# A change to a kernel

A Trainium2 kernel in raw Bass. Each change is traced through the code before it is run; then its result is given, and at the end why.

## The inputs

From the reference program:

~~~python
kernel_name = 'mk_gnn_ffn_d1_gnn_r32_15f210'
~~~

The reference program's inputs, by name, type and shape:

~~~text
x: float32 [256, 768]
src: int32 [8192]
dst: int32 [8192]
L0_gnn_W1: float32 [768, 6144]
L0_gnn_a_src1: float32 [8, 768]
L0_gnn_a_dst1: float32 [8, 768]
L0_gnn_b1: float32 [6144]
L0_gnn_W2: float32 [6144, 768]
L0_gnn_a_src2: float32 [1, 768]
L0_gnn_a_dst2: float32 [1, 768]
L0_gnn_b2: float32 [768]
L0_ffn_attn_q: float32 [4, 768, 768]
L0_ffn_attn_k: float32 [4, 768, 768]
L0_ffn_attn_v: float32 [4, 768, 768]
L0_ffn_attn_o: float32 [4, 768, 768]
L0_ffn_ffn_wi: float32 [4, 768, 96]
L0_ffn_ffn_wo: float32 [4, 96, 768]
L0_ffn_ln1: float32 [4, 768]
L0_ffn_ln2: float32 [4, 768]
L0_ffn_ln_f: float32 [768]
L0_ffn_rel_emb: float32 [32, 12]
L0_ffn_gate_w: float32 [2, 768, 8]
L0_ffn_moe_w1: float32 [2, 8, 768, 96]
L0_ffn_moe_w2: float32 [2, 8, 96, 768]
~~~

## The kernel

This version passes the check below. Parts that the changes do not touch are left out, as marked.

~~~python
from contextlib import ExitStack, contextmanager
import numpy as np
import concourse.bass as bass
from concourse import mybir
F32 = mybir.dt.float32
F32R = mybir.dt.float32r
BF16 = mybir.dt.bfloat16
I32 = mybir.dt.int32
ALU = mybir.AluOpType
ACT = mybir.ActivationFunctionType
AX = mybir.AxisListType.X
P = 128
N = 256
NB = N // P
D = 768
KC = D // P
HALF = D // 2
SLAB = KC * HALF
E = 8192
EC = E // P
GH = 8
L = 4
H = 12
DK = 64
F = 96
NE = 8
NBUCKET = 32
RING = 4
GNN_SLABS = 4 * GH
PAIR_SLABS = 24
SLABS = GNN_SLABS + L // 2 * PAIR_SLABS + 2
REL = 2 * N - 1
BW = REL - P + 1
MASKED = -1e30
BIG = 3e38
FIRST_POS = (0, 10)
WI_POS = (8, 18)
WO_POS = (9, 23)
WI_WIDTH = (F, F + NE)
W1_POS, W2_POS = 19, 21
AHEAD = 2
POOL_SPLITS = ((7, 10, 11), (17, 20, 21, 22, 24, 25))
LAST_BANKS = (6, 4, 5)
EXPERT_BANK = (2, 1, 3, 0, 1, 2)
PB = 4
class Chain:
    def __init__(self, eng, sem):
        self.eng, self.sem, self.base, self.n = eng, sem, 0, 0
    def link(self, ins):
        self.n += 1
        ins.then_inc(self.sem, 1)
        self.eng.wait_ge(self.sem, self.base + self.n)
    @contextmanager
    def loop(self, start, end, per):
        first = self.base + self.n
        with self.eng.Fori(start, end) as it:
            self.base, self.n = it * per + (first - start * per), 0
            yield it
            assert self.n == per, (self.n, per)
        self.base, self.n = first + (end - start) * per, 0
def build(nc, x, src, dst, slabs, avec, a2, b1c, b2, ln1c, ln2c, lnf, rel, ident_in,
          iota_in, buckets_in, earlier_in, out):
    with ExitStack() as ctx:
        def sb(name, shape, dt=F32):
            return ctx.enter_context(nc.sbuf_tensor(name, shape, dt))
        def sem(name):
            return ctx.enter_context(nc.semaphore(name))
# ... lines 68 to 70 left out
        act_hi = sb("act_hi", [P, KC, N], F32R)
        act_lo = sb("act_lo", [P, KC, N], F32R)
# ... lines 73 to 85 left out
        earlier = sb("earlier", [P, NE, NE])
        holds = sb("holds", [P, H + 1])
        with ExitStack() as gctx:
            def gsb(name, shape, dt=F32):
                return gctx.enter_context(nc.sbuf_tensor(name, shape, dt))
# ... lines 91 to 149 left out
        bank = [ctx.enter_context(nc.psum_tensor(f"bank{b}", [P, 512], F32)) for b in range(8)]
        dist_dram = nc.dram_tensor("dist_dram", (P, H, REL), F32, kind="Internal").ap()
# ... lines 152 to 172 left out
        act_hi_ready = sem("act_hi_ready")
        act_lo_ready = sem("act_lo_ready")
        vec_ready = sem("vec_ready")
        onehot_ready = sem("onehot_ready")
        onehot_used = sem("onehot_used")
# ... lines 178 to 235 left out
        def slab_shape(pos):
            if pos in WI_POS:
                return P, KC * WI_WIDTH[WI_POS.index(pos)]
            if pos in WO_POS:
                return F, D
            return P, SLAB
        def halves(b):
            return bank[b][:, :].rearrange("p (c n) -> p c n", c=2)
        def turned(c):
            return halves(4 + 2 * (c // 3) + c % 3 // 2)[:, c % 3 % 2, :]
        def cols(half):
            return slice(half * HALF, (half + 1) * HALF)
        def pair_round(it, pos):
            return it * (PAIR_SLABS // RING) + (GNN_SLABS // RING + pos // RING + 1)
        def pair_slab(it, pos):
            return it * PAIR_SLABS + (GNN_SLABS + pos)
# ... lines 252 to 262 left out
            def load_pos(it, pos):
                rows, n = slab_shape(pos)
                r = pos % RING
                sp.wait_ge(lo_ready[r], pair_round(it, pos) - 1)
                sp.dma_start(raw[0:rows, r, 0:n], slabs[pair_slab(it, pos), 0:rows, 0:n])\
                    .then_inc(raw_loaded[r], 16)
# ... lines 269 to 277 left out
        def _(pool):
# ... lines 279 to 284 left out
            def power(n):
                pool.wait_ge(rs_ready, n)
                nc.gpsimd.tensor_tensor(rs_out[:, :], rs_in[:, :], minus_half[:, :], ALU.pow)\
                    .then_inc(rstd_ready, 1)
            def head_vectors(i, source):
                pool.dma_start(av[:, :, :], source.partition_broadcast(P)).then_inc(av_loaded, 16)
            def split(r, hi, rows=P, n=SLAB):
                pool.wait_ge(hi_ready, hi)
                nc.gpsimd.tensor_tensor(w_lo[0:rows, r, 0:n], raw[0:rows, r, 0:n],
                                        w_hi[0:rows, r, 0:n].bitcast(F32), ALU.subtract)\
                    .then_inc(lo_ready[r], 1)
            def split_pos(it, pos):
                split(pos % RING, pair_slab(it, pos + 1), *slab_shape(pos))
            power(1)
            head_vectors(0, avec[0])
            pool.wait_ge(dist_ready, 1)
            pool.dma_start(dist_dram.rearrange("p h r -> h p r"),
                           dist[:, :].unsqueeze(1).to_broadcast([H, P, REL])).then_inc(dist_stored, 16)
            pool.wait_ge(alpha_ready, 1)
            head_vectors(1, avec[1])
            with pool.Fori(2, GH) as i:
                pool.wait_ge(alpha_ready, i)
                head_vectors(i, avec[i])
                split(3, i * 4)
            pool.wait_ge(alpha_ready, GH)
            head_vectors(GH, a2)
            split(3, GH * 4)
            power(2)
            pool.wait_ge(agg2_full, 4)
            pool.wait_ge(dist_stored, 16)
            skew = bass.AP(tensor=dist_dram.tensor, offset=dist_dram.offset + P - 1,
                           ap=[[H * REL - 1, P], [REL, H], [1, BW]])
            pool.dma_start(bias[:, :, :], skew).then_inc(bias_loaded, 16)
            pool.dma_start(lnf_sb[:, :], lnf.partition_broadcast(P)).then_inc(bias_loaded, 16)
            power(3)
            with pool.Fori(0, L // 2) as it:
                for par in range(2):
                    for pos in POOL_SPLITS[par][:2]:
# ... lines 323 to 331 left out
        def _(act):
# ... lines 333 to 336 left out
            act.dma_start(earlier[:, :, :], earlier_in.partition_broadcast(P)).then_inc(small_loaded, 16)
            def split(k, r, rows=P, n=SLAB, first=False):
                act.wait_ge(raw_loaded[r], 16 * (k + 1))
                if not first:
                    act.wait_ge(slab_used, k * 4 + (r - 3))
                nc.scalar.activation(w_hi[0:rows, r, 0:n], raw[0:rows, r, 0:n], ACT.Copy)\
                    .then_inc(hi_ready, 1)
            def split_pos(it, pos):
                split(it * (PAIR_SLABS // 4) + (GNN_SLABS // 4 + pos // 4), pos % 4, *slab_shape(pos))
            def act_high(m, half, weight=None):
                act.wait_ge(nxT_full, m * 2 + (half + 1))
                for c in range(3 * half, 3 * half + 3):
                    if weight is None:
                        ins = nc.scalar.activation(act_hi[:, c, :], turned(c), ACT.Copy)
                    else:
                        ins = nc.scalar.activation(act_hi[:, c, :], turned(c), ACT.Copy, scale=weight(c))
                    ins.then_inc(act_hi_ready, 1)
            def h_copy(i, g, slab, buf, b):
                half, tok = divmod(g, 2)
                if tok == 0:
                    act.wait_ge(h_part, i * 2 + (half + 1))
                else:
                    act.wait_ge(slab_used, slab + (half + 1))
                nc.scalar.activation(h_nat[:, buf, tok, cols(half)], bank[b][:, 0:HALF], ACT.Copy)\
                    .then_inc(h_ready, 1)
            def row_spread(i):
                act.wait_ge(alpha_ready, i + 1)
                nc.scalar.activation(srcrow[:, :, :],
                                     alpha[:, 0, :].unsqueeze(2).to_broadcast([P, NB, P]),
                                     ACT.Copy).then_inc(row_ready, 1)
            def graph_exp(i):
                act.wait_ge(gmax_ready, i + 1)
                for b in range(NB):
                    nc.scalar.activation(z_sb[:, b, :], e_sb[:, b, :], ACT.Exp, scale=-1.0,
                                         bias=gmax[:, b:b + 1]).then_inc(gexp_ready, 1)
            def graph_pT(i):
                act.wait_ge(gpT_full, i + 1)
                nc.scalar.activation(gpT[:, :, :], halves(7), ACT.Copy).then_inc(gpT_ready, 1)
            def elu_bias(i, p, banks=(6, 7, 6)):
                act.wait_ge(agg_full, i * 3 + (p + 1))
                if p == 2:
                    act.wait_ge(elu_ready, i * 3 + 1)
                for c in range(2):
                    col = i * KC + (2 * p + c)
                    nc.scalar.activation(elu_y[:, p % 2, c, :], halves(banks[p])[:, c, :], ACT.Identity,
                                         bias=b1_sb[:, bass.ds(col, 1)]).then_inc(y_ready, 1)
            def elu_exp(i, p):
                act.wait_ge(elu_min_ready, i * 3 + (p + 1))
                nc.scalar.activation(elu_m[:, p % 2], elu_m[:, p % 2], ACT.Exp).then_inc(elu_exp_ready, 1)
            def elu_high(i, p, to=hid_hi):
                act.wait_ge(elu_ready, i * 3 + (p + 1))
                nc.scalar.activation(to[:, 2 * p:2 * p + 2, :], elu_g[:, p % 2], ACT.Copy)\
                    .then_inc(hid_hi_ready, 1)
            def elu_all(i, banks=(6, 7, 6), to=hid_hi, between=None):
                elu_bias(i, 0, banks)
                elu_exp(i, 0)
                elu_bias(i, 1, banks)
                elu_exp(i, 1)
                elu_high(i, 0, to)
                if between is not None:
                    between()
                elu_bias(i, 2, banks)
                elu_exp(i, 2)
                elu_high(i, 1, to)
                elu_high(i, 2, to)
            def squares(m, g):
                half, tok = divmod(g, 2)
                act.wait_ge(res_ready, (m - 1) * 4 + (g + 1))
                nc.scalar.activation(v_nat[:, tok, cols(half)], res[:, tok, cols(half)], ACT.Square,
                                     accum_out=ssq4[:, tok, half:half + 1]).then_inc(sq_ready, 1)
            def norm_begin(m, weight):
                squares(m, 0)
                squares(m, 1)
                act_high(m, 0, weight)
                squares(m, 2)
            def norm_end(m, weight, row=None, between=None):
                squares(m, 3)
                act_high(m, 1, weight)
                if row is not None:
                    act.wait_ge(rstd_ready, m + 2)
                    nc.scalar.activation(spread[:, :, :], rs_out[:, :].unsqueeze(2).to_broadcast([P, NB, P]),
                                         ACT.Copy).then_inc(spread_ready, 1)
                    if between is not None:
                        between()
                    act.wait_ge(row2_full, row)
                    nc.scalar.activation(rms_row[:, :], bank[3][:, 0:N], ACT.Copy).then_inc(rms_row_ready, 1)
            def ln1(ly):
                return lambda c: ln1_sb[:, bass.ds(ly * KC + c, 1)]
            def ln2(ly):
                return lambda c: ln2_sb[:, bass.ds(ly * KC + c, 1)]
            act_high(0, 0)
            act_high(0, 1)
            for r in range(3):
                split(0, r, first=True)
            for g in range(3):
                h_copy(0, g, 0, 0, 4 + g % 2)
            split(0, 3, first=True)
            h_copy(0, 3, 0, 0, 5)
            row_spread(0)
            act.wait_ge(count_full, 1)
            for b in range(NB):
                nc.scalar.activation(count[:, b, :], bank[2 + b][:, 0:N], ACT.Copy).then_inc(count_ready, 1)
            act.wait_ge(dist_full, 1)
            nc.scalar.activation(dist[:, :], bank[0][0:H, 0:REL], ACT.Copy).then_inc(dist_ready, 1)
            split(1, 0)
            for g in range(3):
                h_copy(1, g, 2, 1, 4 + g % 2)
            split(1, 1)
            h_copy(1, 3, 2, 1, 5)
            graph_exp(0)
            graph_pT(0)
            with act.Fori(0, (GH - 2) // 2) as it:
                for u in range(2):
                    i = it * 2 + u
                    row_spread(i + 1)
                    elu_all(i)
                    h_copy(i + 2, 0, i * 4 + 4, u, 4)
                    split(i + 1, 2)
                    h_copy(i + 2, 1, i * 4 + 4, u, 5)
                    split(i + 1, 3)
                    h_copy(i + 2, 2, i * 4 + 4, u, 4)
                    graph_exp(i + 1)
                    h_copy(i + 2, 3, i * 4 + 4, u, 5)
                    split(i + 2, 0)
                    split(i + 2, 1)
                    graph_pT(i + 1)
            row_spread(GH - 1)
            graph_exp(GH - 1)
            elu_all(GH - 2, LAST_BANKS, between=lambda: graph_pT(GH - 1))
            split(GH - 1, 2)
            split(GH - 1, 3)
            elu_all(GH - 1, LAST_BANKS, act_hi)
            split_pos(0, 0)
            split_pos(0, 1)
            for g in range(4):
                h_copy(GH, g, GNN_SLABS - 2, 0, g)
            row_spread(GH)
            graph_exp(GH)
            graph_pT(GH)
            norm_begin(1, ln1(0))
            def scores_exp(ly, hd):
                b = hd % PB
                act.wait_ge(max_ready, ly * H + (hd + 1))
                for qb in range(NB):
                    nc.scalar.activation(prob[:, b, qb, :], prob[:, b, qb, :], ACT.Exp, scale=-1.0,
                                         bias=nmax[:, b, qb:qb + 1],
                                         accum_out=psums[:, b, qb:qb + 1]).then_inc(exp_ready, 1)
            def probT_copy(ly, hd):
                act.wait_ge(pT_full, ly * H + (hd + 1))
                if hd >= 2:
                    act.wait_ge(ctx_full, ly * (H // 2) + hd // 2)
                nc.scalar.activation(probT[:, hd % 2], halves(4 + hd % 2), ACT.Copy).then_inc(pT_ready, 1)
            def context_high(ly, j):
                act.wait_ge(ctx_full, ly * (H // 2) + (j + 1))
                nc.scalar.activation(hid_hi[:, j, :], bank[6 + j % 2][:, 0:N], ACT.Copy)\
                    .then_inc(ctx_hi_ready, 1)
# ... lines 493 to 545 left out
                    def expert_gelu(f):
                        act.wait_ge(scaled_ready, it * KC + (f + 1))
                        if f >= 2:
                            act.wait_ge(weighted_ready, it * KC + (f - 1))
                        nc.scalar.activation(gel[:, f % 2, :], scaled[:, f % 2, :], ACT.Gelu)\
                            .then_inc(gelu_ready, 1)
                    def expert_high(f):
                        act.wait_ge(weighted_ready, it * KC + (f + 1))
                        nc.scalar.activation(hid_hi[:, f, :], hidc[:, f % 2, :], ACT.Copy)\
                            .then_inc(m_hi_ready, 1)
# ... lines 556 to 566 left out
        def _(dve):
            own = Chain(dve, dve_step)
            def hold(k):
                nc.vector.memset(holds[:, k:k + 1], 0.0)
            def split(s, r, rows=P, n=SLAB):
                dve.wait_ge(hi_ready, s + 1)
                nc.vector.tensor_tensor(w_lo[0:rows, r, 0:n], raw[0:rows, r, 0:n],
                                        w_hi[0:rows, r, 0:n].bitcast(F32), ALU.subtract)\
                    .then_inc(lo_ready[r], 1)
            def split_pos(it, pos):
                split(pair_slab(it, pos), pos % 4, *slab_shape(pos))
            def act_low(m, half, weight=None):
                for c in range(3 * half, 3 * half + 3):
                    dve.wait_ge(act_hi_ready, m * KC + (3 * half + (3 if c % 3 == 2 else 2)))
                    high = act_hi[:, c, :].bitcast(F32)
                    if weight is None:
                        ins = nc.vector.tensor_tensor(act_lo[:, c, :], turned(c), high, ALU.subtract)
                    else:
                        ins = nc.vector.scalar_tensor_tensor(act_lo[:, c, :], turned(c), weight(c), high,
                                                             ALU.mult, ALU.subtract)
                    ins.then_inc(act_lo_ready, 1)
            def ln1(ly):
                return lambda c: ln1_sb[:, bass.ds(ly * KC + c, 1)]
            def ln2(ly):
                return lambda c: ln2_sb[:, bass.ds(ly * KC + c, 1)]
            def layernorm(t, to, n, done):
                for b in range(NB):
                    ins = nc.vector.bn_aggr(mv[:, b, :], stats[:, b, :, :])
                own.link(ins)
                nc.vector.tensor_scalar(rs_in[:, :], mv[:, :, 1], 1e-5, None, ALU.add).then_inc(rs_ready, 1)
                dve.wait_ge(rstd_ready, n)
                for g in range(4):
                    half, b = divmod(g, 2)
                    nc.vector.tensor_scalar(to[:, b, cols(half)], t[:, b, cols(half)], mv[:, b, 0:1],
                                            rs_out[:, b:b + 1], ALU.subtract, ALU.mult).then_inc(done, 1)
            def alphas(i, buf, half):
                if half == 0:
                    dve.wait_ge(av_loaded, (i + 1) * 16)
                for tok in range(NB):
                    dve.wait_ge(h_ready, i * 4 + (2 * half + tok + 1))
                    hold(2 * half + tok)
                    for v in range(2):
                        ins = nc.vector.tensor_tensor_reduce(
                            out=prod[:, 2 * v + tok, :], in0=h_nat[:, buf, tok, cols(half)],
                            in1=av[:, v, cols(half)], scale=1.0, scalar=0.0, op0=ALU.mult, op1=ALU.add,
                            accum_out=apart[:, 2 * v + tok, half:half + 1])
                own.link(ins)
                if half == 1:
                    nc.vector.tensor_tensor(alpha[:, :, :].rearrange("p v t -> p (v t)"), apart[:, :, 0],
                                            apart[:, :, 1], ALU.add).then_inc(alpha_ready, 1)
            def graph_max(i):
                dve.wait_ge(row_full, i + 1)
                dve.wait_ge(alpha_ready, i + 1)
                if not (isinstance(i, int) and i == 0):
                    dve.wait_ge(gpT_full, i)
                for b in range(NB):
                    ins = nc.vector.tensor_scalar(z_sb[:, b, :], bank[7][:, 0:N], alpha[:, 1, b:b + 1],
                                                  None, ALU.add)
                own.link(ins)
                own.link(nc.vector.scalar_tensor_tensor(e_sb[:, :, :], z_sb[:, :, :], 0.2, z_sb[:, :, :],
                                                        ALU.mult, ALU.max))
                hold(H)
                for b in range(NB):
                    ins = nc.vector.tensor_tensor_reduce(
                        out=e_sb[:, b, :], in0=e_sb[:, b, :], in1=mask[:, b, :], scale=-1.0, scalar=BIG,
                        op0=ALU.add, op1=ALU.min, accum_out=gmax[:, b:b + 1])
                ins.then_inc(gmax_ready, 1)
            def graph_norm(i):
                dve.wait_ge(gexp_ready, i * 2 + 2)
                for b in range(NB):
                    ins = nc.vector.tensor_tensor_reduce(
                        out=e_sb[:, b, :], in0=z_sb[:, b, :], in1=count[:, b, :], scale=1.0, scalar=0.0,
                        op0=ALU.mult, op1=ALU.add, accum_out=gsum[:, b:b + 1])
                own.link(ins)
                own.link(nc.vector.tensor_scalar(gsum[:, :], gsum[:, :], 1e-16, None, ALU.add))
                own.link(nc.vector.reciprocal(grec[:, :], gsum[:, :]))
                for b in range(NB):
                    ins = nc.vector.tensor_scalar(e_sb[:, b, :], e_sb[:, b, :], grec[:, b:b + 1], None,
                                                  ALU.mult)
                ins.then_inc(gp_ready, 1)
            def elu_min(i, p):
                dve.wait_ge(y_ready, i * 6 + (2 * p + 2))
                nc.vector.tensor_scalar(elu_m[:, p % 2], elu_y[:, p % 2], 0.0, None, ALU.min)\
                    .then_inc(elu_min_ready, 1)
            def elu_top(i, p):
                dve.wait_ge(elu_exp_ready, i * 3 + (p + 1))
                nc.vector.scalar_tensor_tensor(elu_g[:, p % 2], elu_m[:, p % 2], -1.0, elu_y[:, p % 2],
                                               ALU.add, ALU.max).then_inc(elu_ready, 1)
            def elu_low(i, p, high=hid_hi, to=hid_lo):
                dve.wait_ge(hid_hi_ready, i * 3 + (p + 1))
                nc.vector.tensor_tensor(to[:, 2 * p:2 * p + 2, :], elu_g[:, p % 2],
                                        high[:, 2 * p:2 * p + 2, :].bitcast(F32), ALU.subtract)\
                    .then_inc(hid_lo_ready, 1)
            def elu_all(i, high=hid_hi, to=hid_lo, between=None):
                elu_min(i, 0)
                if between is not None:
                    between()
                elu_min(i, 1)
                elu_top(i, 0)
                elu_low(i, 0, high, to)
                elu_min(i, 2)
                elu_top(i, 1)
                elu_low(i, 1, high, to)
                elu_top(i, 2)
                elu_low(i, 2, high, to)
            dve.wait_ge(x_loaded, 32)
            for b in range(NB):
                for half in range(2):
                    ins = nc.vector.bn_stats(stats[:, b, half, :], res[:, b, cols(half)])
            own.link(ins)
            layernorm(res, h_nat[:, 0], 1, nx_ready)
            act_low(0, 0)
            act_low(0, 1)
            dve.wait_ge(idx_loaded, 48)
            nc.vector.tensor_copy(idx_f[:, :], idx_i[:, :, :].rearrange("p a c -> p (a c)"))
            own.link(nc.vector.tensor_copy(iota_b[:, :], iota[:, :]))
            split(0, 0)
            split(1, 1)
            def one_hots(c, side):
                for k in range(4):
                    for end in range(2):
                        col = c * 16 + (4 * side + k + EC * end)
                        ins = nc.vector.tensor_scalar(onehot[side][:, k, end, :], iota_b[:, :],
                                                      idx_f[:, bass.ds(col, 1)], None, ALU.is_equal)
                ins.then_inc(onehot_ready, 1)
            one_hots(0, 0)
            one_hots(0, 1)
            split(2, 2)
            one_hots(0, 2)
            one_hots(0, 3)
            split(3, 3)
            for half in range(2):
                alphas(0, 0, half)
            with own.loop(1, EC // 16, 0) as c:
                for side in range(4):
                    dve.wait_ge(onehot_used, c * 4 + (side - 3))
                    one_hots(c, side)
            split(4, 0)
            dve.wait_ge(count_ready, 2)
            own.link(nc.vector.tensor_scalar(mask[:, :, :], count[:, :, :], 0.0, MASKED, ALU.is_equal,
                                             ALU.mult))
            graph_max(0)
            dve.wait_ge(small_loaded, 7 * 16)
            for b in range(NB):
                ins = nc.vector.tensor_tensor(res[:, b, :], res[:, b, :], b2_sb[:, :], ALU.add)
            own.link(ins)
            graph_norm(0)
            for half in range(2):
                alphas(1, 1, half)
            split(5, 1)
            with own.loop(0, (GH - 2) // 2, 2 * (2 + 2 + 3)) as it:
                for u in range(2):
                    i = it * 2 + u
                    elu_all(i)
                    split(i * 4 + 6, 2)
                    graph_max(i + 1)
                    alphas(i + 2, u, 0)
                    graph_norm(i + 1)
                    split(i * 4 + 8, 0)
                    alphas(i + 2, u, 1)
                    split(i * 4 + 9, 1)
            graph_max(GH - 1)
            elu_all(GH - 2, between=lambda: graph_norm(GH - 1))
            split(GNN_SLABS - 2, 2)
            elu_all(GH - 1, act_hi, act_lo)
            split_pos(0, 0)
            split_pos(0, 1)
            for half in range(2):
                alphas(GH, 0, half)
            graph_max(GH)
            graph_norm(GH)
            for g in range(4):
                half, tok = divmod(g, 2)
                dve.wait_ge(agg2_full, g + 1)
                own.link(nc.vector.tensor_tensor(x1[:, tok, cols(half)], bank[g][:, 0:HALF],
                                                 res[:, tok, cols(half)], ALU.add))
                last = nc.vector.bn_stats(stats[:, tok, half, :], x1[:, tok, cols(half)])
            own.link(last)
            layernorm(x1, res, 2, res_ready)
            def rms_start(m):
                dve.wait_ge(sq_ready, m * 4)
                own.link(nc.vector.tensor_tensor(ssq[:, :], ssq4[:, :, 0], ssq4[:, :, 1], ALU.add))
                nc.vector.tensor_scalar(rs_in[:, :], ssq[:, :], 1.0 / D, 1e-6, ALU.mult, ALU.add)\
                    .then_inc(rs_ready, 1)
# ... lines 751 to 764 left out
            def scores_norm(ly, hd):
                b = hd % PB
                dve.wait_ge(exp_ready, ly * (2 * H) + (2 * hd + 2))
                own.link(nc.vector.reciprocal(prec[:, b, :], psums[:, b, :]))
                for qb in range(NB):
                    ins = nc.vector.tensor_scalar(prob[:, b, qb, :], prob[:, b, qb, :],
                                                  prec[:, b, qb:qb + 1], None, ALU.mult)
                ins.then_inc(p_ready, 1)
            def context_low(ly, j):
                dve.wait_ge(ctx_hi_ready, ly * (H // 2) + (j + 1))
                nc.vector.tensor_tensor(hid_lo[:, j, :], bank[6 + j % 2][:, 0:N],
                                        hid_hi[:, j, :].bitcast(F32), ALU.subtract)\
                    .then_inc(ctx_lo_ready, 1)
            def add_blocks(m, weight, announced, scale=False):
                for g, (full, value) in enumerate(announced):
                    half, tok = divmod(g, 2)
# ... lines 781 to 822 left out
            with own.loop(0, L // 2, 2 * dense + 11) as it:
                for par in range(2):
# ... lines 825 to 869 left out
                    nc.vector.scalar_tensor_tensor(base[0:F, :], bank[0][0:F, 0:N], 0.0, rms_row[0:F, :],
                                                   ALU.max, ALU.mult).then_inc(base_ready, 1)
                    dve.wait_ge(base_hi_ready, ly + 1)
                    nc.vector.tensor_tensor(hid_lo[0:F, KC, :], base[0:F, :],
                                            hid_hi[0:F, KC, :].bitcast(F32), ALU.subtract)\
                        .then_inc(base_lo_ready, 1)
                    def expert_scaled(f):
                        if f % 3 < 2:
                            dve.wait_ge(m_part, it * 4 + (f // 3 * 2 + f % 3 + 1))
                        else:
                            dve.wait_ge(slab_used, pair_slab(it, W1_POS + f // 3 + 1))
                        if f >= 2:
                            dve.wait_ge(gelu_ready, it * KC + (f - 1))
                        nc.vector.tensor_tensor(scaled[:, f % 2, :], bank[EXPERT_BANK[f]][:, 0:N], rms_row[:, :],
                                                ALU.mult).then_inc(scaled_ready, 1)
# ... lines 885 to 888 left out
                    def expert_low(f):
                        dve.wait_ge(m_hi_ready, it * KC + (f + 1))
                        nc.vector.tensor_tensor(hid_lo[:, f, :], hidc[:, f % 2, :],
                                                hid_hi[:, f, :].bitcast(F32), ALU.subtract)\
                            .then_inc(m_lo_ready, 1)
# ... lines 894 to 916 left out
        def _(pe):
            def split3(to, a_hi, a_lo, b_hi, b_lo, start, stop):
                nc.tensor.matmul(to, a_hi, b_hi, start=start, stop=False)
                nc.tensor.matmul(to, a_hi, b_lo, start=False, stop=False)
                return nc.tensor.matmul(to, a_lo, b_hi, start=False, stop=stop)
            def part(t, r, c, a, b, width=HALF):
                return t[:, r, c * width + a:c * width + b]
            def by_tokens(g, r, a_hi, a_lo, to, start=True, stop=True, ready=None, chunks=range(KC)):
                tok = slice(g % 2 * P, (g % 2 + 1) * P)
                for c in chunks:
                    if ready is not None:
                        ready(c)
                    last = split3(to, a_hi[:, c, tok], a_lo[:, c, tok],
                                  part(w_hi, r, c, 0, HALF), part(w_lo, r, c, 0, HALF),
                                  start and c == 0, stop and c == KC - 1)
                return last
            def by_features(to, r, a, b, width=HALF, ready=None, chunks=range(KC)):
                for c in chunks:
                    if ready is not None:
                        ready(c)
                    last = split3(to, part(w_hi, r, c, a, b, width), part(w_lo, r, c, a, b, width),
                                  act_hi[:, c, :], act_lo[:, c, :], c == 0, c == KC - 1)
                return last
            def turn_half(m, half, t):
                for c in range(3 * half, 3 * half + 3):
                    for b in range(NB):
                        last = nc.tensor.transpose(turned(c)[:, b * P:(b + 1) * P],
                                                   t[:, b, c * P:(c + 1) * P], ident[:, :])
                last.then_inc(nxT_full, 1)
            def turn_tokens(m, half):
                pe.wait_ge(res_ready, (m - 1) * 4 + (2 * half + 2))
                turn_half(m, half, res)
            def features(i, rnd, r, after_first=None):
                for g in range(4):
                    half, tok = divmod(g, 2)
                    if tok == 0:
                        pe.wait_ge(lo_ready[r + half], rnd)
                    if g >= 2 or not (isinstance(i, int) and i == 0):
                        pe.wait_ge(h_ready, i * 4 + (g - 1))
                    last = by_tokens(g, r + half, act_hi, act_lo, bank[4 + g % 2][:, 0:HALF])
                    last.then_inc(slab_used if tok else h_part, 1)
                    if g == 0 and after_first is not None:
                        after_first()
            def source_row(i, wait_y=True):
                pe.wait_ge(row_ready, i + 1)
                if not wait_y:
                    pe.wait_ge(gpT_ready, i)
                elif not (isinstance(i, int) and i == 0):
                    pe.wait_ge(y_ready, i * 6 - 2)
                for b in range(NB):
                    last = nc.tensor.transpose(bank[7][:, b * P:(b + 1) * P], srcrow[:, b, :], ident[:, :])
                last.then_inc(row_full, 1)
            def turn_weights(i):
                pe.wait_ge(gp_ready, i + 1)
                for s in range(NB):
                    for d in range(NB):
                        last = nc.tensor.transpose(halves(7)[:, s, d * P:(d + 1) * P],
                                                   e_sb[:, d, s * P:(s + 1) * P], ident[:, :])
                last.then_inc(gpT_full, 1)
            def aggregate(i, buf, banks=(6, 7, 6)):
                pe.wait_ge(gpT_ready, i + 1)
                for p in range(3):
                    if p == 2 and banks[2] == 6:
                        pe.wait_ge(y_ready, i * 6 + 2)
                    if isinstance(i, int) and i == GH - 1:
                        pe.wait_ge(y_ready, i * 6 + (2 * p - 4))
                    for c in range(2):
                        for s in range(NB):
                            last = nc.tensor.matmul(halves(banks[p])[:, c, :],
                                                    h_nat[:, buf, s, (2 * p + c) * P:(2 * p + c + 1) * P],
                                                    gpT[:, s, :], start=s == 0, stop=s == NB - 1)
                    last.then_inc(agg_full, 1)
            def second_features(i, rnd, r, last_head=False, between=None, hi=hid_hi, lo=hid_lo):
                for g in range(4):
                    half, tok = divmod(g, 2)
                    if tok == 0:
                        pe.wait_ge(lo_ready[r + half], rnd)
                    ready = (lambda c: pe.wait_ge(hid_lo_ready, i * 3 + (c // 2 + 1))) if g == 0 else None
                    last = by_tokens(g, r + half, hi, lo, bank[g][:, 0:HALF], start=False,
                                     stop=last_head, ready=ready)
                    if tok:
                        last.then_inc(slab_used, 1)
                    elif last_head:
                        last.then_inc(h_part, 1)
                    if g == 1 and between is not None:
                        between()
            pe.wait_ge(pool_const, 1)
            for b in range(NB):
                nc.tensor.matmul(bank[2 + b][:, 0:N], zeros[:, 0:P], zeros[:, 0:N], start=True, stop=False)
            pe.wait_ge(x_loaded, 32)
            for half in range(2):
                pe.wait_ge(nx_ready, 2 * half + 2)
                turn_half(0, half, h_nat[:, 0])
            pe.wait_ge(act_lo_ready, KC)
            features(0, 1, 0)
            with pe.Fori(0, EC // 16) as c:
                for side in range(4):
                    pe.wait_ge(onehot_ready, c * 4 + (side + 1))
                    for k in range(4):
                        for b in range(NB):
                            last = nc.tensor.matmul(bank[2 + b][:, 0:N],
                                                    onehot[side][:, k, 1, b * P:(b + 1) * P],
                                                    onehot[side][:, k, 0, :], start=False, stop=False)
                    last.then_inc(onehot_used, 1)
            for b in range(NB):
                last = nc.tensor.matmul(bank[2 + b][:, 0:N], zeros[:, 0:P], zeros[:, 0:N], start=False, stop=True)
            last.then_inc(count_full, 1)
            pe.wait_ge(small_loaded, 7 * 16)
            nc.tensor.matmul(bank[0][0:H, 0:REL], rel_sb[:, :], buckets[:, :], start=True, stop=True)\
                .then_inc(dist_full, 1)
            features(1, 1, 2, after_first=lambda: source_row(0))
            pe.wait_ge(dist_ready, 1)
            pe.wait_ge(count_ready, 2)
            for b in range(4):
                nc.tensor.matmul(bank[b][:, 0:HALF], zeros[:, 0:P], zeros[:, 0:HALF], start=True, stop=False)
            turn_weights(0)
            with pe.Fori(0, (GH - 2) // 2) as it:
                for u in range(2):
                    i = it * 2 + u
                    aggregate(i, u)
                    features(i + 2, i + 2, 0, after_first=lambda: source_row(i + 1))
                    second_features(i, i + 2, 2, between=lambda: turn_weights(i + 1))
            source_row(GH - 1, wait_y=False)
            aggregate(GH - 2, 0, LAST_BANKS)
            turn_weights(GH - 1)
            aggregate(GH - 1, 1, LAST_BANKS)
            second_features(GH - 2, GH, 0)
            second_features(GH - 1, GH, 2, last_head=True, hi=act_hi, lo=act_lo)
            source_row(GH, wait_y=False)
            turn_weights(GH)
            pe.wait_ge(gpT_ready, GH + 1)
            for g in range(4):
                half, d = divmod(g, 2)
                for s in range(NB):
                    last = nc.tensor.matmul(bank[g][:, 0:HALF], gpT[:, s, d * P:(d + 1) * P],
                                            h_nat[:, 0, s, cols(half)], start=s == 0, stop=s == NB - 1)
                last.then_inc(agg2_full, 1)
            def scores(ly, hd):
                j, b = divmod(hd, 2)
                rows = slice(b * DK, (b + 1) * DK)
                if hd >= 4:
                    pe.wait_ge(max_ready, ly * H + (hd - 3))
                for qb in range(NB):
                    last = nc.tensor.matmul(halves(hd % 4)[:, qb, :],
                                            qT[rows, j, qb * P:(qb + 1) * P], kT[rows, j, :],
                                            start=True, stop=True)
                last.then_inc(s_full, 1)
            def turn_probs(ly, hd):
                pe.wait_ge(p_ready, ly * H + (hd + 1))
                if hd >= 2:
                    pe.wait_ge(pT_ready, ly * H + (hd - 1))
                for kb in range(NB):
                    for qb in range(NB):
                        last = nc.tensor.transpose(halves(4 + hd % 2)[:, kb, qb * P:(qb + 1) * P],
                                                   prob[:, hd % PB, qb, kb * P:(kb + 1) * P], ident[:, :])
                last.then_inc(pT_full, 1)
            def context(ly, j):
                if j >= 2:
                    pe.wait_ge(ctx_lo_ready, ly * (H // 2) + (j - 1))
                for b in range(2):
                    hd = 2 * j + b
                    pe.wait_ge(pT_ready, ly * H + (hd + 1))
                    for kb in range(NB):
                        last = nc.tensor.matmul(bank[6 + j % 2][b * DK:(b + 1) * DK, 0:N],
                                                v_nat[:, kb, hd * DK:(hd + 1) * DK],
                                                probT[:, hd % 2, kb, :], start=kb == 0, stop=kb == NB - 1)
                last.then_inc(ctx_full, 1)
            def row_of_rms(value):
                pe.wait_ge(spread_ready, value)
                for b in range(NB):
                    last = nc.tensor.transpose(bank[3][:, b * P:(b + 1) * P], spread[:, b, :], ident[:, :])
                last.then_inc(row2_full, 1)
            turn_tokens(1, 0)
            with pe.Fori(0, L // 2) as it:
                for par in range(2):
# ... lines 1092 to 1095 left out
                    def low_part(pos):
                        pe.wait_ge(lo_ready[pos % RING], pair_round(it, pos))
                    low = lambda m_: lambda k: pe.wait_ge(act_lo_ready, m_ * KC + (k + 1))
                    low_part(p0)
                    r = p0 % RING
# ... lines 1101 to 1104 left out
                    for n in range(3):
                        last = by_features(bank[n][:, 0:N], r, n * P, (n + 1) * P, chunks=late,
                                           ready=low(m) if n == 0 else None)
                        last.then_inc(slab_used if n == 2 else qk_part, 1)
                        if n == 0:
                            row_of_rms(it * 3 + (par + 1))
                    for n in range(3, 12):
# ... lines 1112 to 1118 left out
                        last = by_features(bank[n % 4][:, 0:N], (p0 + half) % RING, c * P, (c + 1) * P)
                        last.then_inc(slab_used if c == 2 else qk_part, 1)
                    for g in range(4):
                        half, tok = divmod(g, 2)
                        if tok == 0:
                            low_part(p0 + 4 + half)
                        last = by_tokens(g, (p0 + 4 + half) % RING, act_hi, act_lo, bank[4 + g][:, 0:HALF])
                        last.then_inc(slab_used if tok else v_part, 1)
                    pe.wait_ge(qk_ready, ly * 12 + 12)
                    for hd in range(4):
# ... lines 1129 to 1136 left out
                    for g in range(4):
# ... lines 1138 to 1140 left out
                        if g == 3:
                            turn_tokens(m + 1, 0)
                        ready = (lambda k: pe.wait_ge(ctx_lo_ready, ly * KC + (k + 1))) if g == 0 else None
                        last = by_tokens(g, (p0 + 6 + half) % RING, hid_hi, hid_lo, bank[g][:, 0:HALF],
                                         ready=ready)
                        last.then_inc(slab_used if tok else o_part, 1)
                    low_part(WI_POS[par])
                    wi = WI_POS[par] % RING
# ... lines 1149 to 1157 left out
                    if par == 1:
                        row_of_rms(it * 3 + 3)
                        for f in range(KC):
# ... lines 1161 to 1170 left out
                            last = by_features(bank[EXPERT_BANK[f]][:, 0:N], (W1_POS + half) % RING, c * P, (c + 1) * P,
                                               chunks=late if f < 2 else range(KC))
                            last.then_inc(slab_used if c == 2 else m_part, 1)
                            if f == 1:
                                for b in range(NB):
# ... lines 1176 to 1193 left out
                    def base_out(g):
                        half, tok = divmod(g, 2)
                        ts = slice(tok * P, (tok + 1) * P)
                        return split3(bank[g][:, 0:HALF], hid_hi[0:F, KC, ts], hid_lo[0:F, KC, ts],
                                      w_hi[0:F, wo, cols(half)], w_lo[0:F, wo, cols(half)], True, par == 0)
                    if par == 0:
                        for g in range(4):
                            if g == 3:
                                turn_tokens(m + 2, 0)
                            base_out(g).then_inc(slab_used if g == 3 else out_part, 1)
                    else:
                        base_out(0)
                        base_out(1)
                        low_part(W2_POS)
                        for c in range(KC):
                            pe.wait_ge(m_lo_ready, it * KC + (c + 1))
                            for g in range(2):
                                last = by_tokens(g, W2_POS % RING, hid_hi, hid_lo, bank[g][:, 0:HALF],
                                                 start=False, chunks=range(c, c + 1))
                                if c == KC - 1:
                                    last.then_inc(slab_used if g else out_part, 1)
                        pe.wait_ge(scaled_ready, it * KC + KC)
                        base_out(2)
# ... lines 1217 to 1223 left out
def kernel(x, src, dst, **w):
    import concourse.bacc as bacc
    from concourse.bass_utils import run_bass_kernel_spmd
    def columns(t, k=KC):
        t = np.asarray(t)
        return t.reshape(k, P, 2, t.shape[1] // 2).transpose(2, 1, 0, 3).reshape(2, P, -1)
    def g(name):
        return np.asarray(w[name])
    slabs = np.zeros((SLABS, P, SLAB), np.float32)
    at = 0
    def put(t):
        nonlocal at
        slabs[at:at + len(t), :t.shape[1], :t.shape[2]] = t
        at += len(t)
# ... lines 1238 to 1277 left out
    for name, a in arrays.items():
        a = np.ascontiguousarray(a)
        ins[f"in_{name}"] = a
        args.append(nc.dram_tensor(f"in_{name}", a.shape, mybir.dt.from_np(a.dtype),
                                   kind="ExternalInput").ap())
    out = nc.dram_tensor("out", (N, D), F32, kind="ExternalOutput").ap()
# ... lines 1284 to 1286 left out
~~~

## The check

Each version is built for the chip and then run in the instruction-level simulator with its race detector on. The run must end, and the outputs must be finite and agree with the reference within bounds. A version can fail by a data race, a semaphore race, a deadlock, NaN or inf, wrong values, a read of memory that it has not written, or a refusal by the build. The simulator fills memory that was never written with NaN and refuses most reads of bytes that still belong to an earlier tile. The race detector takes semaphore waits and drains, with what follows from them, as order. Queue order serves between TensorE's matmuls and transposes, except in the row-tile case below; on another engine it does not order a compute instruction's write after an earlier compute instruction's read, whatever the distance. It also counts as data races, when nothing orders them, two engines on one PSUM bank and 32-partition quadrant, reads included; two matmuls from different row tiles of one tiling mode into one bank and quadrant; and two Pool instructions in which different Q7 cores both read or both write the same 16 partitions, the cores being counted from each operand's start partition. A wait on an engine's compute instruction covers its earlier compute instructions. Most reads of SBUF or PSUM bytes last written under another tensor's name are refused, padding included.

## Change 1, to the kernel above

~~~diff
--- before.py
+++ after.py
@@ -297,6 +297,8 @@
                 split(pos % RING, pair_slab(it, pos + 1), *slab_shape(pos))
             power(1)
             head_vectors(0, avec[0])
+            for slab in range(1, RING):
+                split(slab, slab + 1)
             pool.wait_ge(dist_ready, 1)
             pool.dma_start(dist_dram.rearrange("p h r -> h p r"),
                            dist[:, :].unsqueeze(1).to_broadcast([H, P, REL])).then_inc(dist_stored, 16)
@@ -424,27 +426,27 @@
                 return lambda c: ln1_sb[:, bass.ds(ly * KC + c, 1)]
             def ln2(ly):
                 return lambda c: ln2_sb[:, bass.ds(ly * KC + c, 1)]
+            split(0, 0, first=True)
             act_high(0, 0)
             act_high(0, 1)
-            for r in range(3):
+            for r in range(1, RING):
                 split(0, r, first=True)
-            for g in range(3):
+            for g in range(4):
                 h_copy(0, g, 0, 0, 4 + g % 2)
-            split(0, 3, first=True)
-            h_copy(0, 3, 0, 0, 5)
             row_spread(0)
             act.wait_ge(count_full, 1)
             for b in range(NB):
                 nc.scalar.activation(count[:, b, :], bank[2 + b][:, 0:N], ACT.Copy).then_inc(count_ready, 1)
             act.wait_ge(dist_full, 1)
             nc.scalar.activation(dist[:, :], bank[0][0:H, 0:REL], ACT.Copy).then_inc(dist_ready, 1)
+            h_copy(1, 0, 2, 1, 4)
+            graph_exp(0)
+            h_copy(1, 1, 2, 1, 5)
             split(1, 0)
-            for g in range(3):
-                h_copy(1, g, 2, 1, 4 + g % 2)
+            h_copy(1, 2, 2, 1, 4)
+            graph_pT(0)
+            h_copy(1, 3, 2, 1, 5)
             split(1, 1)
-            h_copy(1, 3, 2, 1, 5)
-            graph_exp(0)
-            graph_pT(0)
             with act.Fori(0, (GH - 2) // 2) as it:
                 for u in range(2):
                     i = it * 2 + u
@@ -675,13 +677,12 @@
                     ins = nc.vector.bn_stats(stats[:, b, half, :], res[:, b, cols(half)])
             own.link(ins)
             layernorm(res, h_nat[:, 0], 1, nx_ready)
+            split(0, 0)
             act_low(0, 0)
             act_low(0, 1)
             dve.wait_ge(idx_loaded, 48)
             nc.vector.tensor_copy(idx_f[:, :], idx_i[:, :, :].rearrange("p a c -> p (a c)"))
             own.link(nc.vector.tensor_copy(iota_b[:, :], iota[:, :]))
-            split(0, 0)
-            split(1, 1)
             def one_hots(c, side):
                 for k in range(4):
                     for end in range(2):
@@ -689,30 +690,26 @@
                         ins = nc.vector.tensor_scalar(onehot[side][:, k, end, :], iota_b[:, :],
                                                       idx_f[:, bass.ds(col, 1)], None, ALU.is_equal)
                 ins.then_inc(onehot_ready, 1)
-            one_hots(0, 0)
-            one_hots(0, 1)
-            split(2, 2)
-            one_hots(0, 2)
-            one_hots(0, 3)
-            split(3, 3)
-            for half in range(2):
-                alphas(0, 0, half)
+            for side in range(4):
+                one_hots(0, side)
             with own.loop(1, EC // 16, 0) as c:
                 for side in range(4):
                     dve.wait_ge(onehot_used, c * 4 + (side - 3))
                     one_hots(c, side)
-            split(4, 0)
+            for half in range(2):
+                alphas(0, 0, half)
             dve.wait_ge(count_ready, 2)
             own.link(nc.vector.tensor_scalar(mask[:, :, :], count[:, :, :], 0.0, MASKED, ALU.is_equal,
                                              ALU.mult))
             graph_max(0)
+            alphas(1, 1, 0)
+            graph_norm(0)
             dve.wait_ge(small_loaded, 7 * 16)
             for b in range(NB):
                 ins = nc.vector.tensor_tensor(res[:, b, :], res[:, b, :], b2_sb[:, :], ALU.add)
             own.link(ins)
-            graph_norm(0)
-            for half in range(2):
-                alphas(1, 1, half)
+            split(4, 0)
+            alphas(1, 1, 1)
             split(5, 1)
             with own.loop(0, (GH - 2) // 2, 2 * (2 + 2 + 3)) as it:
                 for u in range(2):
@@ -946,17 +943,20 @@
             def turn_tokens(m, half):
                 pe.wait_ge(res_ready, (m - 1) * 4 + (2 * half + 2))
                 turn_half(m, half, res)
-            def features(i, rnd, r, after_first=None):
-                for g in range(4):
+            def features(i, rnd, r, after_first=None, after_third=None, groups=range(4), ready=None):
+                for g in groups:
                     half, tok = divmod(g, 2)
                     if tok == 0:
                         pe.wait_ge(lo_ready[r + half], rnd)
                     if g >= 2 or not (isinstance(i, int) and i == 0):
                         pe.wait_ge(h_ready, i * 4 + (g - 1))
-                    last = by_tokens(g, r + half, act_hi, act_lo, bank[4 + g % 2][:, 0:HALF])
+                    last = by_tokens(g, r + half, act_hi, act_lo, bank[4 + g % 2][:, 0:HALF],
+                                     ready=ready if g == 0 else None)
                     last.then_inc(slab_used if tok else h_part, 1)
                     if g == 0 and after_first is not None:
                         after_first()
+                    if g == 2 and after_third is not None:
+                        after_third()
             def source_row(i, wait_y=True):
                 pe.wait_ge(row_ready, i + 1)
                 if not wait_y:
@@ -1007,29 +1007,32 @@
             for half in range(2):
                 pe.wait_ge(nx_ready, 2 * half + 2)
                 turn_half(0, half, h_nat[:, 0])
-            pe.wait_ge(act_lo_ready, KC)
-            features(0, 1, 0)
-            with pe.Fori(0, EC // 16) as c:
+            def count_edges(c, side):
+                pe.wait_ge(onehot_ready, c * 4 + (side + 1))
+                for k in range(4):
+                    for b in range(NB):
+                        last = nc.tensor.matmul(bank[2 + b][:, 0:N], onehot[side][:, k, 1, b * P:(b + 1) * P],
+                                                onehot[side][:, k, 0, :], start=False, stop=False)
+                last.then_inc(onehot_used, 1)
+            features(0, 1, 0, groups=(0, 1), ready=lambda c: pe.wait_ge(act_lo_ready, c + 1))
+            for side in range(4):
+                count_edges(0, side)
+            features(0, 1, 0, groups=(2, 3))
+            with pe.Fori(1, EC // 16) as c:
                 for side in range(4):
-                    pe.wait_ge(onehot_ready, c * 4 + (side + 1))
-                    for k in range(4):
-                        for b in range(NB):
-                            last = nc.tensor.matmul(bank[2 + b][:, 0:N],
-                                                    onehot[side][:, k, 1, b * P:(b + 1) * P],
-                                                    onehot[side][:, k, 0, :], start=False, stop=False)
-                    last.then_inc(onehot_used, 1)
+                    count_edges(c, side)
             for b in range(NB):
                 last = nc.tensor.matmul(bank[2 + b][:, 0:N], zeros[:, 0:P], zeros[:, 0:N], start=False, stop=True)
             last.then_inc(count_full, 1)
             pe.wait_ge(small_loaded, 7 * 16)
             nc.tensor.matmul(bank[0][0:H, 0:REL], rel_sb[:, :], buckets[:, :], start=True, stop=True)\
                 .then_inc(dist_full, 1)
-            features(1, 1, 2, after_first=lambda: source_row(0))
+            source_row(0)
+            features(1, 1, 2, after_third=lambda: turn_weights(0))
             pe.wait_ge(dist_ready, 1)
             pe.wait_ge(count_ready, 2)
             for b in range(4):
                 nc.tensor.matmul(bank[b][:, 0:HALF], zeros[:, 0:P], zeros[:, 0:HALF], start=True, stop=False)
-            turn_weights(0)
             with pe.Fori(0, (GH - 2) // 2) as it:
                 for u in range(2):
                     i = it * 2 + u
~~~

### Trace

1. The hunks in order.
- Pool: `split(slab, slab + 1)` for slabs 1, 2, 3 after `head_vectors(0, ...)`. Touches raw, w_hi, w_lo, hi_ready, lo_ready[1..3].
- ACT prologue: slab 0 is split before `act_high`, slabs 1 to 3 after it, then `h_copy(0, 0..3)`. `graph_exp(0)`, `graph_pT(0)` and `split(1, 0)` move between the copies of head 1. Touches banks 4, 5, 7, hi_ready, h_ready.
- DVE: `split(0, 0)` goes ahead of `act_low`. Splits 1 to 3 leave. `alphas(0, ...)` follows the one-hot loop. `alphas(1, 1, 0)` precedes `graph_norm(0)`, and `split(4, 0)` moves later.
- PE `features`: new `groups`, `ready` and `after_third` arguments.
- PE prologue: `pe.wait_ge(act_lo_ready, KC)` goes. Group 0 gets `ready=lambda c: pe.wait_ge(act_lo_ready, c + 1)`. The first edge count sits between groups 1 and 2. `source_row(0)` precedes `features(1, ...)`, and `turn_weights(0)` follows its third group.

2. Pool splits. Does hi_ready name the right slab? ACT increments it in the order of slabs 0, 1, 2, 3, so values 2, 3, 4 mean slabs 1, 2, 3, as `split(1, 2)`, `split(2, 3)`, `split(3, 4)` ask. The operands are F32 or F32R SBUF tiles with the form of the existing Pool split, so no PSUM operand reaches GpSimd.

3. Can the increments of lo_ready[1] by two engines mix? DVE's `split(5, 1)` waits hi_ready 6. ACT's sixth split, `split(1, 1)`, waits raw_loaded[1] at 32 and slab_used at 4 + (1 - 3) = 2. Slab 1 is used only after PE met `lo_ready[1] >= 1`, which is Pool's increment. That chain orders Pool's write, PE's read and DVE's later write. Slot 2 goes the same way with slab 6, and slot 3 stays on Pool, where the `i = 2` trip waits hi_ready 8. These close.

4. ACT and DVE start. `split(0, 0, first=True)` needs only raw_loaded[0] at 16, with hi_ready becoming 1. DVE's `split(0, 0)` waits for that 1. Its w_lo slot 0 is published by lo_ready[0] = 1. ACT is not waiting on DVE there except through nxT_full, and layernorm precedes the split in DVE order, so no cycle forms.

5. The first edge count. PE runs groups 0 and 1 and then waits onehot_ready 1 to 4. DVE makes these with no wait on onehot_used for c = 0. Groups 2 and 3 need lo_ready[1] >= 1 from Pool and h_ready 1 and 2, from ACT copies 0 and 1 (h_part 1, slab_used 1). Trip c = 1 of DVE waits onehot_used 1 to 4, given before groups 2 and 3. The last trip, c = 3, waits 9 to 12 and PE consumes 13 to 16. The counts agree.

6. Head 1 for a deadlock. PE group 0 needs h_ready 3, group 1 needs 4, group 2 needs 5 from `h_copy(1, 0)`. `graph_exp(0)` needs gmax_ready 1, whose row_full comes from `source_row(0)`, now ahead of `features(1)`. Then `h_copy(1, 1)` gives 6, which `alphas(1, 1, 0)` needs. `av_loaded >= 32` follows dist_ready and alpha_ready 1, both earlier. `graph_norm(0)` gives gp_ready 1 for `turn_weights(0)`. Meanwhile ACT's `h_copy(1, 2)` waits h_part 4, incremented by group 2 before `after_third`. `graph_pT(0)` and `h_copy(1, 3)` (slab_used 4) follow. No cycle.

7. The dropped full wait. Did `act_lo_ready >= 6` guard only act_lo? `turned(c)` is `halves(4 + 2 * (c // 3) + c % 3 // 2)[:, c % 3 % 2, :]`. For c = 0 this is bank 4, columns 0 to 255. For c = 1 it is bank 4, columns 256 to 511. Chunk 2 is bank 5, chunks 3 and 4 are bank 6, chunk 5 is bank 7. Group 0 of `features` writes `bank[4 + g % 2][:, 0:HALF]`, which is bank 4, columns 0 to 383. So the old wait also protected the transposed input.

8. The new timing on bank 4. In `by_tokens`, `ready(0)` waits only `act_lo_ready >= 1`, then `split3` issues a matmul with start=True over columns 0 to 383. On DVE, `act_low(0, 0)` performs c = 0, increments to 1, then runs c = 1, reading `turned(1)` in bank 4, columns 256 to 511. Columns 256 to 383 overlap, and the whole operand shares bank and quadrants.

9. Could another wait cover c = 1? `lo_ready[0] >= 1` comes from DVE's `split(0, 0)`, which precedes `act_low`. nxT_full and nx_ready are earlier still. `ready(1)`, waiting for 2, is executed after the three chunk-0 matmuls are issued. Pool's splits touch lo_ready[1..3], which PE waits on only in later groups. So nothing orders DVE's read for c = 1 before PE's first matmul. ACT's read of `turned(1)` is safe, since c = 0 of `act_low` waits act_hi_ready at 0 + 2 = 2. The DVE read is not. The PSUM page of the Trainium skill says a TensorE write and a VectorE read on one bank and quadrant at once raise a collision and must be guarded by semaphore.

10. Group 1 writes bank 5 after group 0's `ready(5)` reached act_lo_ready 6, so that bank closes. The later per-chunk use, `low(m)`, writes banks 0 to 2, outside the turned banks 4 to 7, which is why that idiom holds there.

11. DVE order after the counts. `alphas(1, 1, 0)` rewrites apart after `graph_max(0)` waited alpha_ready 1, which covers the last read of apart. The res addition stays linked. `turn_weights(0)` overwrites bank 7 after gp_ready 1, which follows graph_max's reads. These close.

12. Weighing. Slab counts, head-1 ordering and edge counts close. The fault is the missing order between PE's first matmul of `features(0, ...)` into bank 4 and DVE's `act_low` read for chunk 1. It is present on every schedule as an unordered pair and comes early in the run. Possible wrong values in act_lo chunk 1 would only follow from it. The forecast is a data race on PSUM bank 4.

Verdict before the run: it fails with a data race (chance of passing: 3 in 100).

### Result

The version failed with a data race.

~~~text
PsumBankConflict: PSUM bank conflict (core 0): PE WRITE(bank4) and the earlier DVE READ(bank4) both use PSUM bank 4, partitions 0-31, and nothing orders them: the earlier instruction is DVE instruction #14 and engine PE is only synchronized with DVE instructions through #13.
Prior Instruction I-1610 : DVE TensorTensor wait:S[act_hi_ready]>=2 out=[dt.float32r@act_lo_set+256:[[1536, 128], [1, 256]]] in=[dt.float32@bank4_set+256:[[512, 128], [1, 256]], dt.float32@act_hi_set+256:[[1536, 128], [1, 256]]] op=AluOpType.subtract  update:S[act_lo_ready]++1
Current Instruction I-3442 :  PE Matmult wait:S[act_lo_ready]>=1 out=[dt.float32@bank4_set:[[512, 128], [1, 384]]] in=[dt.float32r@w_hi_set:[[9216, 128], [1, 384]], dt.float32r@act_hi_set:[[1536, 128], [1, 128]]] start_tensor_calc=True stop_tensor_calc=False tile_size=(128, 128) tile_position=(0, 0) 
~~~

## Trying a fix

Steps 8 and 9 found this: DVE instruction #14 reads `turned(1)` from bank 4, while PE's first matmul waits only `act_lo_ready` at 1, covering DVE through #13. The chunk-0 wait must reach 2, the count which that read itself increments; later chunks may keep theirs.

~~~diff
--- before.py
+++ after.py
@@ -1015,5 +1015,5 @@
                                                 onehot[side][:, k, 0, :], start=False, stop=False)
                 last.then_inc(onehot_used, 1)
-            features(0, 1, 0, groups=(0, 1), ready=lambda c: pe.wait_ge(act_lo_ready, c + 1))
+            features(0, 1, 0, groups=(0, 1), ready=lambda c: pe.wait_ge(act_lo_ready, max(c + 1, 2)))
             for side in range(4):
                 count_edges(0, side)
~~~

Bank 4 holds only chunks 0 and 1, so a count of 2 orders both DVE reads before the first matmul, and `act_hi_ready` at 2 orders ACT's reads as well. Bank 5 is written only after count 6. DVE reaches 2 without needing `features`, so no cycle appears. The remaining risk is a fault in the moved splits or head-1 order that the early stop hid; recounting their waits shows none. Chance of passing: 90 in 100.

The patched version passed the check.

The run confirms that waiting for 2 removes the conflict, and the check reports no other fault; the patched version was not run on a chip. The patch cures the fault. It gives up only the overlap of the three chunk-0 matmuls of group 0 with DVE's chunk-1 read, and keeps the per-chunk waits from chunk 1 on. No run tested each hunk alone.

## Why change 1 failed

The deciding rule is that two engines on one PSUM bank and quadrant need an order, whichever columns they touch; it stands in the check's text and in the PSUM page of the Trainium skill. Before the change, `pe.wait_ge(act_lo_ready, KC)` covered all six reads. On a chip, an actual overlap would bring a collision error with wrong read data, and a matmul that lands first overwrites the input.

The trace in hindsight. The verdict was right. Steps 7 to 9 decided it: the bank map of `turned(c)`, the reads still open at a count of 1, and the search for another covering wait, which found none. Step 10 correctly cleared bank 5, and the patched version's pass agrees with it.

The patched version's pass settles, for the simulator, the doubts over Pool splits, shared lo_ready semaphores, the edge count order and head 1's possible deadlock.

To carry over. When one wait for a whole stage becomes a wait per chunk, list every buffer the old wait protected, the producer's PSUM inputs included, and check that the first write to a bank is ordered after the other engines' reads of every chunk placed in that bank on the same 32-partition quadrants.
